# A change to a kernel

A Trainium2 kernel in raw Bass. Each change is traced through the code before it is run; then its result is given, and at the end why.

## The inputs

From the reference program:

~~~python
kernel_name = 'mk_seq_preln_d2_jaxref_r4_0e266a'
~~~

The reference program's inputs, by name, type and shape:

~~~text
L0_attn_x: float32 [1, 4096, 256]
L0_attn_Wk: float32 [64, 256]
L0_attn_Wv: float32 [64, 256]
L0_attn_Wq: float32 [64, 256]
L0_attn_fast_alpha: float32 []
L0_attn_slow_alpha: float32 []
L0_attn_nm_w1: float32 [128, 64]
L0_attn_nm_b1: float32 [128]
L0_attn_nm_w2: float32 [64, 128]
L0_attn_nm_b2: float32 [64]
L0_attn_ir_w1: float32 [64, 256]
L0_attn_ir_b1: float32 [64]
L0_attn_ir_w2: float32 [1, 64]
L0_attn_ir_b2: float32 [1]
L0_attn_pw: float32 [3, 256]
L0_attn_Wo: float32 [256, 64]
L0_attn_norm_w: float32 [64]
L0_ffn_w_router: float32 [256, 8]
L0_ffn_w1: float32 [8, 256, 1024]
L0_ffn_b1: float32 [8, 1024]
L0_ffn_w2: float32 [8, 1024, 256]
L0_ffn_b2: float32 [8, 256]
L1_attn_time_decay: float32 [256]
L1_attn_time_first: float32 [256]
L1_attn_W_tm: float32 [256, 768]
L1_attn_g1: float32 [256]
L1_attn_b1: float32 [256]
L1_attn_tmk: float32 [1, 1, 256]
L1_attn_tmv: float32 [1, 1, 256]
L1_attn_tmr: float32 [1, 1, 256]
L1_attn_W_cm: float32 [256, 1024]
L1_attn_W_cp: float32 [1024, 256]
L1_attn_g2: float32 [256]
L1_attn_b2: float32 [256]
L1_attn_cmk: float32 [1, 1, 256]
L1_attn_cmr: float32 [1, 1, 256]
L1_ffn_w1_w: float32 [1024, 256]
L1_ffn_w1_s: float32 [1024]
L1_ffn_w2_w: float32 [1024, 256]
L1_ffn_w2_s: float32 [1024]
L1_ffn_h1_w: float32 [1024, 1024]
L1_ffn_h1_s: float32 [1024]
L1_ffn_h2_w: float32 [1024, 1024]
L1_ffn_h2_s: float32 [1024]
L1_ffn_w3_w: float32 [256, 1024]
L1_ffn_w3_s: float32 [256]
~~~

## The kernel

This version passes the check below. Parts that the changes do not touch are left out, as marked.

~~~python
import concourse.bass as bass
from concourse import mybir
from contextlib import ExitStack
S, D, DS, HID, NE = 4096, 256, 64, 1024, 8
CH = 128
NC = S // CH
KT = D // 128
BT = 512
NB = S // BT
CPB = BT // CH
PJ = 3 * DS + 3
LOGIT = 0.8472978603872034
LEVELS = 7
TT = 256
# ... lines 15 to 19 left out
        self.eng, self.sem, self.done, self.here, self.at = eng, sem, 0, 0, None
# ... lines 21 to 37 left out
def build(nc, A):
    fp32, f32r, i32, u32 = mybir.dt.float32, mybir.dt.float32r, mybir.dt.int32, mybir.dt.uint32
    ALU, ACT, AX = mybir.AluOpType, mybir.ActivationFunctionType, mybir.AxisListType
    ds = bass.ds
    ctx = ExitStack()
    with ctx:
        def sem(name):
            return ctx.enter_context(nc.semaphore(name))
# ... lines 46 to 50 left out
        def bank(name):
            return ctx.enter_context(nc.psum_tensor(name, [128, 512], fp32))
# ... lines 53 to 62 left out
        def sb(name, shape, dt=fp32, to=None):
            return (to or ctx).enter_context(nc.sbuf_tensor(name, shape, dt))
        def f32(ap):
            return ap.bitcast(fp32)
        ident = sb("ident", [128, 128])
        one_m = sb("one_m", [128, 128])
        slotz = sb("slotz", [128, NC, 2], i32)
        sloty = sb("sloty", [128, NC, 2], i32)
        gate1 = sb("gate1", [128, NC])
        gate2 = sb("gate2", [128, NC])
        tiles0 = sb("tiles0", [1, NE + 1], i32)
        own0 = sb("own0", [1, NE], i32)
        small = sb("small", [128, 16, NC])
# ... lines 76 to 82 left out
        CK = WORDS // (128 * NC)
        lowb = sb("lowb", [128, CK], i32)
        px = ctx.enter_context(ExitStack())
# ... lines 86 to 91 stand in the diff
        wcat = sb("wcat", [128, KT, PJ], to=pa)
        wvT = sb("wvT", [128, KT, DS], to=pa)
        ir1T = sb("ir1T", [128, KT, DS], to=pa)
        ir2T = sb("ir2T", [DS, 1], to=pa)
# ... lines 96 to 107 stand in the diff
        zt = sb("zt", [128, 2, D], to=pa)
        zT = sb("zT", [128, KT, BT], to=pa)
        vT = sb("vT", [DS, BT], to=pa)
# ... lines 111 to 115 left out
        lam = sb("lam", [128, 2], to=pa)
        rev = sb("rev", [128, 2], to=pa)
        beta = sb("beta", [128, 2], to=pa)
# ... lines 119 to 154 stand in the diff
        XL = 4
        ld_x = [sem(f"x_loaded_{n}") for n in range(XL)]
        ld_w = sem("weights_and_scalars_loaded")
# ... lines 158 to 164 left out
        sq_rdy, sq_done = sem("sqrt_wanted"), sem("sqrt_done")
# ... lines 166 to 171 left out
        po_st, gc_ps, gc_rdy, ns_rdy, nst_ps, o_rdy, ot_ps, oT_rdy, wo_ps, x1_rdy = (
            sem("partial_output_steps"), sem("gate_columns_in_psum"), sem("gate_columns_taken"), sem("ns_ready"),
            sem("ns_back_in_psum"), sem("o_ready"), sem("oT_in_psum"), sem("oT_ready"), sem("attn_out_in_psum"),
# ... lines 175 to 177 left out
        rk_rdy, rk_ps, sl_rdy, scat = sem("mask_ready"), sem("ranks_in_psum"), sem("slots_ready"), sem("rows_scattered")
        ck_ld, ck_st = [sem1(f"check_loaded_{q}") for q in range(2)], sem1("check_taken")
        assert WORDS == NC * 128 * CK
        bulk = sem("weights_copied_and_zeros_stored")
# ... lines 182 to 187 stand in the diff
        for i in range(NB + 2):
            if i >= 2:
                n_ += 1
                VE_SQ[i - 2] = n_
            if 1 <= i < NB + 1:
                n_ += 1
                RO_SQ[i - 1] = n_
        half = [slice(m * DS, (m + 1) * DS) for m in range(2)]
# ... lines 196 to 200 left out
        def _(sp):
            for n in range(XL):
                cs = slice(n * NC // XL, (n + 1) * NC // XL)
                sp.dma_start(x_tok[:, cs, :], x_tok_d[:, cs, :]).then_inc(ld_x[n], 16)
# ... lines 205 to 213 stand in the diff
            sp.wait_ge(nu_out, 2 * NB + 2)
            sp.dma_start(raw_d, A["ffn"]).then_inc(bulk, 16)
            sp.wait_ge(consts, 2)
            for d_, a0, a1 in fills:
# ... lines 218 to 223 stand in the diff
            pool.wait_ge(sl_rdy, b + 1)
            for c in range(b * CPB, (b + 1) * CPB):
# ... lines 226 to 229 left out
        def _(pool):
            go = Steps(pool, p_st)
            go(nc.gpsimd.memset(ident[:, :], 0.0))
            nc.gpsimd.memset(one_m[:, :], 1.0)
            go(nc.gpsimd.memset(tri[:, :], 1.0))
            go(nc.gpsimd.affine_select(out=ident[:, :], in_=ident[:, :], compare_op=ALU.not_equal, fill=1.0,
# ... lines 236 to 268 left out
        def _(dve):
# ... lines 270 to 273 left out
            def ln_stats():
                for c in range(NC):
                    if c % (NC // XL) == 0:
                        dve.wait_ge(ld_x[c * XL // NC], 16)
                    last = V.bn_stats(st[:, c, :], x_tok[:, c, :])
# ... lines 279 to 282 left out
                V.tensor_scalar(small[:, T0, :], mv[:, :, 1], 1e-5, None, ALU.add).then_inc(sq_rdy, 1)
            dve.sem_inc(nu_out, 2)
# ... lines 285 to 291 stand in the diff
                go(V.tensor_scalar(beta[:, m:m + 1], al, -1.0, 1.0, ALU.mult, ALU.add))
                V.memset(pw_s[:, m, 0:1], 0.0)
                go(V.tensor_tensor_scan(pw_s[:, m, 1:129], al.broadcast_to([128, 128]), ident[:, :], 0.0,
# ... lines 295 to 300 left out
            for m in range(2):
                V.tensor_copy(maskL[:, m, 0, :], B[0][:, m * 128:(m + 1) * 128])
                V.tensor_copy(lamr[half[m], :], B[1][half[m], 128 * (m + 1):128 * (m + 2)]).then_inc(mk_cp, 1)
# ... lines 304 to 310 stand in the diff
            with dve.Fori(0, NB) as b:
                for j in range(CPB):
                    c = b * CPB + j
                    dve.wait_ge(zt_free, c + 1)
                    V.tensor_scalar(zt[:, j % 2, :], row(x_tok, c), row(mv, c)[:, 0:1],
                                    small[:, RSTD, ds(c, 1)], ALU.subtract, ALU.mult).then_inc(z_rdy, 1)
# ... lines 317 to 335 left out
            last.then_inc(sq_rdy, 1)
            dve.wait_ge(sq_done, 2)
# ... lines 338 to 355 left out
            def prepare(t, p, j):
# ... lines 357 to 360 left out
                V.tensor_scalar(KQ[:, p, j, 1, :], pr[:, pj(0)], u, None, ALU.mult).then_inc(kq_rdy, 1)
            def right_side(t, p, j):
# ... lines 363 to 369 left out
                V.tensor_scalar(X[:, p, j, 0, 1, :], pr[:, pj(DS)], beta[:, 1:2], u, ALU.mult, ALU.mult).then_inc(x_rdy, 1)
# ... lines 371 to 380 left out
            def apply(t, p, n):
                for j in range(2):
# ... lines 383 to 386 left out
                    V.tensor_tensor(x_, x_, B[2 + j][:, 0:256],
                                    ALU.subtract if n == 0 else ALU.add).then_inc(ap_rdy, 1)
            def rows_w(t, p, j):
                c = t * 2 + j
                dve.wait_ge(w_ps, c + 1)
                V.tensor_tensor(Wb[:, j, :].rearrange("p (m n) -> p m n", m=2), X[:, p, j, 0, :, :],
                                B[6][:, 0:128].rearrange("p (m n) -> p m n", m=2), ALU.subtract).then_inc(w_rdy, 1)
            def new_state(t, j):
# ... lines 395 to 403 left out
                V.tensor_scalar(k_, from_fast, by(T0), None, ALU.mult).then_inc(po_st, 1)
                V.scalar_tensor_tensor(v_, from_fast, -0.5, v_, ALU.mult, ALU.add).then_inc(po_st, 1)
                dve.wait_ge(po_st, c * 5 + 1)
                V.scalar_tensor_tensor(k_, from_slow, by(T2), k_, ALU.mult, ALU.add).then_inc(po_st, 1)
# ... lines 408 to 469 left out
            V.tensor_scalar(small[:, NG_, :], small[:, UN, :], 0.1, None, ALU.mult).then_inc(rk_rdy, 1)
            go(V.tensor_scalar(seen[:, 0, :], iota8[:, 0, :], float(S // 128), None, ALU.mult))
            def blk(b):
                return slice(b * CPB, (b + 1) * CPB)
            def neurons(b):
                q = b % 2
                dve.wait_ge(gc_rdy, b + 1)
                go(V.tensor_tensor(bN, gN[:, q, :], NU[:, b * BT:(b + 1) * BT], ALU.mult))
                first = 0.0 if b == 0 else nsT[:, 1 - q, BT - 1:BT]
                V.tensor_tensor_scan(nsT[:, q, :], aN[:, q, :], bN, first, ALU.mult, ALU.add).then_inc(ns_rdy, 1)
                dve.wait_ge(ns_rdy, b + 1)
            def outputs(b):
                q = b % 2
# ... lines 483 to 489 stand in the diff
                go(V.tensor_tensor(ts, ot[:, q, :, :], ot[:, q, :, :], ALU.mult))
                go(V.tensor_reduce(small[:, RO, blk(b)], ts, AX.X, ALU.add))
                V.tensor_scalar(small[:, RO, blk(b)], small[:, RO, blk(b)], 1.0 / DS, 1e-6, ALU.mult,
                                ALU.add).then_inc(sq_rdy, 1)
            def residual(b, wanted):
                dve.wait_ge(sq_done, wanted)
                go(V.reciprocal(small[:, RO, blk(b)], small[:, RO, blk(b)]))
# ... lines 497 to 503 stand in the diff
                for c in range(b * CPB, (b + 1) * CPB):
                    last = V.bn_stats(st[:, c, :], x_tok[:, c, :])
# ... lines 506 to 509 left out
                V.tensor_scalar(small[:, VE, blk(b)], mv[:, blk(b), 1], 1e-5, None, ALU.add).then_inc(sq_rdy, 1)
            def norm(b, wanted):
                dve.wait_ge(sq_done, wanted)
                go(V.reciprocal(small[:, RST1, blk(b)], small[:, VE, blk(b)]))
                V.scalar_tensor_tensor(small[:, NM, blk(b)], mv[:, blk(b), 0], -1.0, small[:, RST1, blk(b)],
                                       ALU.mult, ALU.mult).then_inc(z1_rdy, 1)
            bc = lambda a: a.rearrange("p (c o) -> p c o", o=1).broadcast_to([128, CPB, NE])
            three = lambda a: a.rearrange("p (c e) -> p c e", e=NE)
            def choose(b):
# ... lines 519 to 521 left out
                for n, (src, m_) in enumerate(((LGb, M1), (lg2[:, :, :], M2))):
                    go(V.tensor_reduce(small[:, m_, blk(b)], src, AX.X, ALU.max))
                    go(V.tensor_tensor(pick[:, :, :], src, bc(small[:, m_, blk(b)]), ALU.is_equal))
                    go(V.scalar_tensor_tensor(pick[:, :, :], pick[:, :, :], -64.0, iota8[:, :, :], ALU.mult, ALU.add))
                    go(V.tensor_reduce(small[:, UN, blk(b)], pick[:, :, :], AX.X, ALU.min))
                    go(V.tensor_tensor(OH[:, blk(b), n, :], pick[:, :, :], bc(small[:, UN, blk(b)]), ALU.is_equal))
                    if n == 0:
                        go(V.scalar_tensor_tensor(lg2[:, :, :], OH[:, blk(b), 0, :], -3e38, LGb, ALU.mult, ALU.add))
                V.tensor_tensor(mask[:, :, :], OH[:, blk(b), 0, :], OH[:, blk(b), 1, :], ALU.add).then_inc(rk_rdy, 1)
            def places(b):
                dve.wait_ge(rk_ps, b + 1)
                rank = B[7][:, 64:64 + CPB * NE].rearrange("p (c o e) -> p c o e", o=1, e=NE).broadcast_to([128, CPB, 2, NE])
                go(V.tensor_tensor(rkoh[:, :, :, :], OH[:, blk(b), :, :], rank, ALU.mult))
                go(V.tensor_reduce(SF[:, blk(b), :], rkoh[:, :, :, :], AX.X, ALU.add))
# ... lines 536 to 548 stand in the diff
                    norm(i - 2, VE_SQ[i - 2])
# ... lines 550 to 555 stand in the diff
            go(V.tensor_tensor(over[:, :, :], wide,
                               thr[:, :].rearrange("p (o t) -> p o t", o=1).broadcast_to([128, NE, S // TT]), ALU.is_gt))
            go(V.tensor_reduce(cnt8[:, 3, :], over[:, :, :], AX.X, ALU.add))
            go(V.tensor_scalar(cnt8[:, 3, :], cnt8[:, 3, :], float(MIN_TILES), None, ALU.max))
            go(V.tensor_tensor_scan(cnt8[:, 2, :], one_m[:, 0:NE], cnt8[:, 3, :], 0.0, ALU.mult, ALU.add))
# ... lines 561 to 588 stand in the diff
                    A_.activation(zT[:, k, :], B[k][:, :], ACT.Copy).then_inc(zT_rdy, 1)
                act.wait_ge(ti_ps, b + 1)
                A_.activation(gT[:, :], B[5][0:DS, :], ACT.Gelu, bias=b_ir1[:, :]).then_inc(gT_rdy, 1)
                act.wait_ge(hd_ps, b + 1)
                A_.activation(hT[:, :], B[6][:, :], ACT.Gelu, bias=b_nm1[:, :]).then_inc(hd_rdy, 1)
            act.wait_ge(sq_rdy, 2)
            A_.activation(small[:, RK, :], small[:, RK, :], ACT.Sqrt)
            A_.activation(small[:, RQ, :], small[:, RQ, :], ACT.Sqrt)
            A_.activation(small[:, P0:P0 + 3, :], small[:, P0:P0 + 3, :], ACT.Exp).then_inc(sq_done, 1)
            def transposed(t, p, j):
                act.wait_ge(kqt_ps, t * 2 + (j + 1))
                A_.activation(KQT[:, p, j, 0:3, :], B[4 + j][:, 0:384].rearrange("p (a n) -> p a n", a=3),
                              ACT.Copy).then_inc(kqt_rdy, 1)
            def square(t, p, n):
                for j in range(2):
                    act.wait_ge(sq_ps, t * (2 * LEVELS - 2) + (2 * n + j + 1))
                    src = B[j][:, :].rearrange("p (a n) -> p a n", a=4)
                    if n < LEVELS - 2:
                        A_.activation(L[:, p, j, (n + 1) % 2, :, :], src, ACT.Copy).then_inc(sq_cp, 1)
                    else:
                        A_.activation(L[:, p, j, (n + 1) % 2, 1::2, :], src[:, 1::2, :], ACT.Copy).then_inc(sq_cp, 1)
            def yt(t):
                act.wait_ge(yt_ps, t + 1)
                A_.activation(YT[:, :, :], B[7][:, 0:256].rearrange("p (j n) -> p j n", j=2),
                              ACT.Copy).then_inc(yt_rdy, 1)
# ... lines 614 to 631 left out
            def gates(b):
                q = b % 2
                act.wait_ge(gc_ps, b + 1)
                if b >= 2:
                    act.wait_ge(ns_rdy, b - 1)
                A_.activation(aN[:, q, :], B[0][0:DS, :], ACT.Copy, bias=1.0, scale=-1.0)
                A_.activation(gN[:, q, :], B[0][0:DS, :], ACT.Copy).then_inc(gc_rdy, 1)
            def root(s_, b, n):
                act.wait_ge(sq_rdy, n)
                A_.activation(small[:, s_, blk(b)], small[:, s_, blk(b)], ACT.Sqrt).then_inc(sq_done, 1)
            def out_columns(b):
# ... lines 643 to 649 stand in the diff
                    last = A_.activation(Z1[:, c, :], x_tok[:, c, :], ACT.Identity, bias=small[:, NM, c:c + 1],
                                         scale=small[:, RST1, c:c + 1])
                last.then_inc(z1_rdy, 1)
            def columns(b):
                act.wait_ge(z1_ps, b + 1)
                if b >= 1:
                    act.wait_ge(lg_ps, b)
# ... lines 657 to 675 stand in the diff
        @block.tensor
        def _(pe):
            T = nc.tensor
            I_ = ident[:, :]
            pe.sem_inc(zt_free, 2)
            pe.wait_ge(mk_rdy, 2)
            for m in range(2):
                T.transpose(B[0][:, m * 128:(m + 1) * 128], maskL[:, m, 1, :], I_)
                T.matmul(B[1][:, m:m + 1], pw_s[0:1, m, 1:129], one_m[0:1, 0:1], start=True, stop=True)
# ... lines 685 to 691 stand in the diff
                    for k in range(KT):
                        last = T.transpose(B[k][:, j * CH:(j + 1) * CH], zt[:, j % 2, k * 128:(k + 1) * 128], I_)
                    last.then_inc(zt_free, 1)
# ... lines 695 to 709 left out
                T.matmul(B[6][:, :], nm1T[:, :], vT[:, :], start=True, stop=True).then_inc(hd_ps, 1)
# ... lines 711 to 714 left out
                T.matmul(B[4][0:DS, :], nm2T[:, :], hT[:, :], start=True, stop=True).then_inc(nu_ps, 1)
# ... lines 716 to 807 left out
            def gate_columns(b):
                if b == 0:
                    pe.wait_ge(rk_rdy, 1)
                else:
                    pe.wait_ge(gc_rdy, b)
                for j in range(CPB):
                    c = b * CPB + j
                    last = T.matmul(B[0][0:DS, j * CH:(j + 1) * CH], small[:, NG_, c:c + 1].broadcast_to([128, DS]), I_,
# ... lines 816 to 840 stand in the diff
                pe.wait_ge(z1_rdy, 2 * b + 2)
                if b >= 1:
                    pe.wait_ge(z1T_rdy, b)
                for j in range(CPB):
                    for k in range(KT):
                        last = T.transpose(B[5 + k][:, j * CH:(j + 1) * CH], Z1[:, b * CPB + j, k * 128:(k + 1) * 128], I_)
                last.then_inc(z1_ps, 1)
# ... lines 848 to 854 stand in the diff
                                        start=(k == 0), stop=(k == KT - 1))
                last.then_inc(lg_ps, 1)
            def ranks(b):
                pe.wait_ge(rk_rdy, b + 2)
                out = lambda c: B[7][:, 64 + c * NE:64 + CPB * NE].rearrange("p (c e) -> p c e", e=NE)
                T.matmul(out(0), tri[:, :], mask[:, :, :], start=True, stop=False)
                T.matmul(out(0), one_m[:, :], seen[:, b % 2:b % 2 + 1, :].broadcast_to([128, CPB, NE]), start=False, stop=False)
                for c in range(CPB - 1):
                    last = T.matmul(out(c + 1), one_m[:, :], mask[:, c:c + 1, :].broadcast_to([128, CPB - 1 - c, NE]),
                                    start=False, stop=c == CPB - 2)
# ... lines 865 to 883 stand in the diff
        pa.close()
        pb = ctx.enter_context(ExitStack())
# ... lines 886 to 893 stand in the diff
        b2s = sb("b2s", [128, NE, D], to=pb)
        xg = sb("xg", [128, 2, D], to=pb)
        xT = [sb(f"xT{h}", [128, KT, TT], f32r, to=pb) for h in "hl"]
# ... lines 897 to 904 stand in the diff
                                                    sem("down_in_psum"), sem("y_ready"), sem("y_stored"))
        hs_free = sem("h_pair_read")
# ... lines 907 to 923 left out
        def _(sp):
            sp.dma_start(b1s[:, :], A["b1T"]).then_inc(eb_ld, 16)
            for e in range(NE):
                sp.dma_start(b2s[:, e, :], A["b2"][e:e + 1, :].broadcast_to([128, D])).then_inc(eb_ld, 16)
            def weights(e):
                sp.wait_ge(ew_free, e + 1)
                sp.dma_start(st1[:, :, :], w1_d[e]).then_inc(ew_ld, 16)
                sp.dma_start(st2[:, :, :], w2_d[e]).then_inc(ew_ld, 16)
            def rows(e, t0, i):
# ... lines 933 to 939 stand in the diff
                own = sp.value_load(own0[0:1, e:e + 1], min_val=MIN_TILES, max_val=S // TT)
                rows(e, t0, 0)
                if e + 1 < NE:
                    weights(e + 1)
# ... lines 944 to 947 left out
            sp.dma_start(xg[:, :, :], z1_d[0:TT, :].rearrange("(j p) d -> p j d", p=128)).then_inc(xg_ld, 16)
        @block.gpsimd
        def _(pool):
            go = Steps(pool, p_st2)
            scatter(pool, NB - 1)
            def split(e, q):
                pool.wait_ge(ew_ld, e * 32 + 32)
                pool.wait_ge(ex_done, e + 1)
# ... lines 956 to 959 left out
                nc.gpsimd.tensor_tensor(w2s[q][1][:, :, :], st2[:, :, :], f32(w2s[q][0][:, :, :]),
                                        ALU.subtract).then_inc(ew_rdy, 1)
                pool.wait_ge(ew_rdy, e + 1)
                pool.sem_inc(ew_free, 1)
# ... lines 964 to 966 left out
        def _(pe):
            T = nc.tensor
            pe.sem_inc(xt_ps, 1)
            pe.sem_inc(ex_done, 2)
# ... lines 971 to 977 left out
            def up(e, t):
                pe.wait_ge(ew_rdy, e + 1)
# ... lines 980 to 1000 left out
            def step(e, t, before, start):
                up(e, t)
                rows_T(t + 1)
                if not start:
                    down(before, t)
                    if before < e:
                        pe.drain().then_inc(ex_done, 1)
# ... lines 1008 to 1037 left out
        def _(dve):
# ... lines 1039 to 1042 left out
            dve.sem_inc(ew_free, 1)
            go = steps.on(dve)
            for e in range(1):
                dve.wait_ge(ew_ld, e * 32 + 32)
                for st_, w in ((st1, w1s[e]), (st2, w2s[e])):
                    go(V.tensor_copy(w[0][:, :, :], st_[:, :, :]))
                V.tensor_tensor(w1s[e][1][:, :, :], st1[:, :, :], f32(w1s[e][0][:, :, :]), ALU.subtract)
# ... lines 1050 to 1055 stand in the diff
                src = B[4][:, :].rearrange("p (k n) -> p k n", k=KT)
                V.tensor_copy(xT[0][:, :, :], src).then_inc(x_st, 1)
                dve.wait_ge(x_st, n + 1)
                V.tensor_tensor(xT[1][:, :, :], src, f32(xT[0][:, :, :]), ALU.subtract).then_inc(xT_rdy, 1)
            def y(e, n):
                dve.wait_ge(y_out, n * 16 + 16)
                for j in range(2):
                    dve.wait_ge(dn_ps, n * 2 + (j + 1))
                    V.tensor_tensor(yt[:, j, :], B[5 + j][:, 0:D], b2s[:, e, :], ALU.add).then_inc(y_rdy, 1)
            def step(e, t, before, start):
                rows_split(t + 1)
                for m in range(0, KH, 2):
# ... lines 1068 to 1077 left out
                    V.tensor_tensor(hs[1][:, m:m + 2, :], h32[:, m:m + 2, :], f32(hs[0][:, m:m + 2, :]),
                                    ALU.subtract).then_inc(h_rdy, 1)
# ... lines 1080 to 1086 left out
        KH = HID // 128
# ... lines 1088 to 1132 left out
        def _(sp):
            for n, v in enumerate(("time_decay", "time_first", "tmk", "tmv", "tmr", "g1", "b1v", "g2", "b2v", "cmk", "cmr")):
                sp.dma_start(vec[:, n, :], A[v]).then_inc(v_ld, 16)
            sp.dma_start(wst, byk(A["W_tm"])).then_inc(wt_ld, 16)
            sp.dma_start(tmr_, A["tm"].rearrange("(o n) -> o n", o=1).broadcast_to([128, 3 * D])).then_inc(wt_ld, 16)
# ... lines 1138 to 1143 left out
        def _(pool):
            P = nc.gpsimd
            def gather(c):
                for n, g in enumerate((g1, g2)):
                    pool.indirect_dma_start(g[:, c % NG, :], None, ym_d,
                                            bass.IndirectOffsetOnAxis(sloty[:, c, n:n + 1].bitcast(u32), 0)).then_inc(g_ld[c % NG], 16)
            for c in range(NG):
                gather(c)
            pool.dma_start(cst[:, :].rearrange("p (k n) -> p k n", k=KT), byk(A["W_cm"])).then_inc(cw_ld, 16)
# ... lines 1153 to 1155 left out
            for n, w in enumerate((wcm, wcp)):
# ... lines 1157 to 1160 left out
                P.tensor_tensor(flat[1], cst[:, :], f32(flat[0]), ALU.subtract).then_inc(cw_rdy, 1)
                pool.wait_ge(cw_rdy, n + 1)
                if n == 0:
                    pool.dma_start(cst[:, :].rearrange("p (k n) -> p k n", k=KH),
                                   A["W_cp"].rearrange("(k p) n -> p k n", p=128)).then_inc(cw_ld, 16)
        VE1, R1, VE2, R2, NM1, NM2 = 0, 1, 2, 3, 4, 5
        @block.vector
        def _(dve):
# ... lines 1169 to 1184 left out
            V.tensor_tensor(wtm[1][:, :, :], wst, f32(wtm[0][:, :, :]), ALU.subtract).then_inc(wts_rdy, 1)
# ... lines 1186 to 1190 left out
            def variances(b):
# ... lines 1192 to 1210 left out
                V.tensor_scalar(small[:, VE2, cs], small[:, VE2, cs], 1e-5, None, ALU.add).then_inc(sq_rdy, 1)
            def scales(b):
                cs = slice(b * CPB, (b + 1) * CPB)
                dve.wait_ge(sq_done, SQ + b + 1)
# ... lines 1215 to 1220 left out
            def low_part(b):
                dve.wait_ge(a3_hi, b + 1)
                V.tensor_tensor(a3s[1][:, :, :], a3[:, :, :], f32(a3s[0][:, :, :]), ALU.subtract).then_inc(a3_rdy, 1)
            def exponents(b):
# ... lines 1225 to 1231 left out
                V.tensor_tensor(E0, prev(MX), now(MX), ALU.subtract).then_inc(e_rdy, 1)
                V.tensor_tensor(E1, K_, now(MX), ALU.subtract).then_inc(e_rdy, 1)
# ... lines 1234 to 1295 left out
        def _(act):
# ... lines 1297 to 1302 left out
            def roots(b):
                act.wait_ge(sq_rdy, SQ + b + 1)
                cs = slice(b * CPB, (b + 1) * CPB)
                A_.activation(small[:, VE1, cs], small[:, VE1, cs], ACT.Sqrt)
                A_.activation(small[:, VE2, cs], small[:, VE2, cs], ACT.Sqrt).then_inc(sq_done, 1)
# ... lines 1308 to 1317 left out
            def inner(b):
# ... lines 1319 to 1326 left out
                A_.activation(a3s[0][:, :, :], a3[:, :, :], ACT.Copy).then_inc(a3_hi, 1)
            def columns(b):
                p = b % 2
                if b >= 2:
                    act.wait_ge(xa_rdy, b - 1)
                for k in range(KT):
                    if b == 0:
                        A_.activation(Z2[:, 0, k, 0:1], B[2 + k][:, 0:1], ACT.Copy)
                    A_.activation(Z2[:, p, k, 1:BT + 1], B[2 + k][:, :], ACT.Copy)
                if b >= 1:
                    last = A_.activation(Z2[:, p, :, 0:1], Z2[:, 1 - p, :, BT:BT + 1], ACT.Copy)
                else:
                    last = A_.activation(sc8[:, 4:5], sc8[:, 3:4], ACT.Copy)
                last.then_inc(zt_rdy, 1)
                act.wait_ge(xt_ps2, b + 1)
                for k in range(KT):
                    last = A_.activation(x2T[:, p, k, :], B[k][:, :], ACT.Copy)
                last.then_inc(xT_cp, 1)
# ... lines 1345 to 1350 left out
            def gates(b):
                act.wait_ge(km_ps, b * 3 + 3)
                for k in range(KT):
                    last = A_.activation(kvr[:, b % 2, 2, k, :], B[k][:, :], ACT.Sigmoid)
                last.then_inc(km_out, 1)
# ... lines 1356 to 1364 left out
            def weights(b):
                act.wait_ge(mn_rdy, b + 1)
                A_.activation(tmp[:, 4, :, :], tmp[:, 4, :, :], ACT.Exp, scale=-1.0)
                A_.activation(tmp[:, 3, :, :], tmp[:, 3, :, :], ACT.Exp).then_inc(mn_exp, 1)
# ... lines 1369 to 1402 left out
        def _(pe):
            T = nc.tensor
# ... lines 1405 to 1450 left out
        KH = HID // 128
# ... lines 1452 to 1475 left out
        def _(sp):
            xa, sx, x3 = byk(xa_d), byk(sx_d), byk(x3_d)
            def load(b, q, first=False):
                sp.dma_start(IN[:, q, 0, :, :], xa[:, :, ds(b * BT, BT)]).then_inc(cin_ld[q], 16)
                if first:
                    sp.dma_start(IN[:, q, 1, :, 1:BT], xa[:, :, 0:BT - 1]).then_inc(cin_ld[q], 16)
                    with nc.allow_non_contiguous_dma(reason="one column of 256 channels"):
                        sp.dma_start(IN[:, q, 1, :, 0:1], xa[:, :, S - 1:S]).then_inc(cin_ld[q], 16)
# ... lines 1484 to 1506 left out
        def _(dve):
# ... lines 1508 to 1513 left out
            def centre(b, q):
                dve.wait_ge(mean_ps, b + 1)
                V.tensor_tensor(IN[:, q, 0, :, :], IN[:, q, 0, :, :], one(B[0][:, :]), ALU.subtract).then_inc(xc_rdy, 1)
            def scale(b, q):
# ... lines 1518 to 1532 left out
                V.tensor_tensor(XNs[1][:, :, :], XN[:, :, :], f32(XNs[0][:, :, :]), ALU.subtract).then_inc(xn_rdy, 1)
            def low(b, m):
                i = m // 2
                dve.wait_ge(kk_hi, b * (KH // 2) + (i + 1))
                V.tensor_tensor(kh[1][:, m:m + 2, :], kq[:, i % 2, :, :], f32(kh[0][:, m:m + 2, :]),
                                ALU.subtract).then_inc(kk_rdy, 1)
# ... lines 1539 to 1586 left out
        def _(act):
# ... lines 1588 to 1591 left out
            def gate(b, q, first=False):
# ... lines 1593 to 1597 left out
                A_.activation(XNs[0][:, :, :], XN[:, :, :], ACT.Copy).then_inc(xn_hi, 1)
# ... lines 1599 to 1603 left out
            def turn(b, q, more=True):
                for m in range(0, KH, 2):
                    act.wait_ge(kq_sq, b * (KH // 2) + (m // 2 + 1))
                    A_.activation(kh[0][:, m:m + 2, :], kq[:, (m // 2) % 2, :, :], ACT.Copy).then_inc(kk_hi, 1)
# ... lines 1608 to 1678 left out
        fw_ld = {n: sem("ffn_loaded_" + n) for n in ("w1", "h1", "h2", "w3")}
# ... lines 1680 to 1692 left out
        def _(sp):
            sp.wait_ge(bulk, BULK)
            sp.dma_start(scl[:, :], A["scales"]).then_inc(sc_ld, 16)
# ... lines 1696 to 1700 left out
            def store(b):
                sp.wait_ge(o_rdy2, b + 1)
                sp.dma_start(byk(A["out"])[:, :, ds(b * BT, BT)], outb[:, :, :]).then_inc(o_out, 16)
# ... lines 1704 to 1712 left out
        def _(dve):
# ... lines 1714 to 1723 left out
            def split(dst, m):
                src = gq[:, m % 4:m % 4 + 2, :]
                go(V.tensor_copy(dst[0][:, m:m + 2, :], src))
                V.tensor_tensor(dst[1][:, m:m + 2, :], src, f32(dst[0][:, m:m + 2, :]), ALU.subtract).then_inc(h_spl, 1)
            def centre(b, q):
                dve.wait_ge(m2_ps, b + 1)
                V.tensor_tensor(xc[:, :, :], x3i[:, q, :, :], one(B[0][:, :]), ALU.subtract).then_inc(c2_rdy, 1)
            def scale(b):
# ... lines 1732 to 1735 left out
                V.tensor_tensor(fT[1][:, :, :], xc[:, :, :], f32(fT[0][:, :, :]), ALU.subtract).then_inc(f_rdy2, 1)
# ... lines 1737 to 1780 left out
        def _(act):
# ... lines 1782 to 1793 left out
            def gated(b):
                for m in range(KH):
                    act.wait_ge(bk_ps, b * (3 * KH) + (m + 1))
                    act.wait_ge(h_spl, b * HS + (2 + (m - 4) // 2 + 1))
                    A_.activation(gq[:, m % 4, :], B[2 + 2 * (m % 3)][:, :], ACT.Silu,
                                  scale=scl[:, off["w1"] + m:off["w1"] + m + 1]).then_inc(a_rdy, 1)
# ... lines 1800 to 1826 left out
        def _(pe):
            T = nc.tensor
# ... lines 1829 to 1844 left out
            def blocks(exact):
# ... lines 1846 to 1852 left out
                def gated(b):
                    pe.wait_ge(f_rdy2, b + 1)
                    pe.wait_ge(fw_ld["w1"], 32)
# ... lines 1856 to 1916 left out
def layout(I):
# ... lines 1918 to 1937 left out
    col = lambda n: g("L1_ffn_" + n).reshape(-1, 128).T
# ... lines 1939 to 1941 left out
def kernel(**inputs):
# ... lines 1943 to 1947 left out
    arrays, A = {}, {}
    for name, a in layout(inputs).items():
        arrays[f"in_{name}_dram"] = a
        A[name] = nc.dram_tensor(f"in_{name}_dram", a.shape, _mybir.dt.from_np(a.dtype), kind="ExternalInput").ap()
    A["out"] = nc.dram_tensor("out_0_dram", (D, S), _mybir.dt.float32, kind="ExternalOutput").ap()
# ... lines 1953 to 1955 left out
~~~

## The check

Each version is built for the chip and then run in the instruction-level simulator with its race detector on. The run must end, and the outputs must be finite and agree with the reference within bounds. A version can fail by a data race, a semaphore race, a deadlock, NaN or inf, wrong values, a read of memory that it has not written, or a refusal by the build. The simulator fills memory that was never written with NaN and refuses most reads of bytes that still belong to an earlier tile.

## Change 1, to the kernel above

~~~diff
--- before.py
+++ after.py
@@ -86,6 +86,13 @@
         x_tok = sb("x_tok", [128, NC, D], to=px)
         pz = ctx.enter_context(ExitStack())
         Z1 = sb("Z1", [128, NC, 256], to=pz)
+        st1 = sb("st1", [128, KT, HID], to=pz)
+        st2 = sb("st2", [128, HID // 128, D], to=pz)
+        OH = sb("OH", [128, NC, 2, NE], to=pz)
+        SF = sb("SF", [128, NC, 2], to=pz)
+        LG = sb("LG", [128, NC, NE], to=pz)
+        cnt8 = sb("cnt8", [128, 4, NE], to=pz)
+        iota8 = sb("iota8", [128, CPB, NE], to=pz)
         pa = ctx.enter_context(ExitStack())
         PR = sb("PR", [128, NC, 200], to=pa)
         NU = sb("NU", [DS, S], to=pa)
@@ -96,12 +103,12 @@
         nm1T = sb("nm1T", [DS, 2 * DS], to=pa)
         nm2T = sb("nm2T", [2 * DS, DS], to=pa)
         wroT = sb("wroT", [128, KT, NE], to=pa)
-        woT = sb("woT", [DS, D], to=pa)
-        woN = sb("woN", [DS, D], to=pa)
+        woT = sb("woT", [2 * DS, D], to=pa)
+        woN = sb("woN", [2 * DS, D], to=pa)
         b_ir1 = sb("b_ir1", [DS, 1], to=pa)
         b_nm1 = sb("b_nm1", [2 * DS, 1], to=pa)
         b_nm2 = sb("b_nm2", [DS, 1], to=pa)
-        normw = sb("normw", [DS, 1], to=pa)
+        normw = sb("normw", [2 * DS, 1], to=pa)
         scal = sb("scal", [128, 4], to=pa)
         st = sb("st", [128, NC, 6], to=pa)
         mv = sb("mv", [128, NC, 2], to=pa)
@@ -119,36 +126,33 @@
         blam = sb("blam", [128, 2], to=pa)
         alC = sb("alC", [128, 2], to=pa)
         state = sb("state", [128, 2, DS], to=pa)
-        KQ = sb("KQ", [128, 2, 2, 4, DS], to=pa)
+        st2f = st2[:, :, :].rearrange("p k d -> p (k d)")
+        KQT = st1[:, :, :].rearrange("p k n -> p (k n)").rearrange("p (a b c n) -> p a b c n", a=2, b=2, c=4)
+        KQ = st2f[:, 0:1024].rearrange("p (a b c n) -> p a b c n", a=2, b=2, c=4)
+        X = st2f[:, 1024:2048].rearrange("p (a b c d n) -> p a b c d n", a=2, b=2, c=2, d=2)
         KR = sb("KR", [128, 2, 2, 2, DS], to=pa)
-        KQT = sb("KQT", [128, 2, 2, 4, 128], to=pa)
-        X = sb("X", [128, 2, 2, 2, 2, DS], to=pa)
         L = sb("L", [128, 2, 2, 2, 4, 128], to=pa)
         QM = sb("QM", [128, 2, 2, 2, 128], to=pa)
         YT = sb("YT", [128, 2, 128], to=pa)
         lamr = sb("lamr", [128, 128], to=pa)
         Wb = sb("Wb", [128, 2, 128], to=pa)
         Lv = L[:, :, :, :, :, :].rearrange("p a b c d e -> p (a b c d e)")
+        oT2 = Lv[:, 7 * BT:7 * BT + 256].rearrange("p (q n) -> p q n", q=2)
         aN, gN, nsT = (Lv[0:DS, n * 2 * BT:(n + 1) * 2 * BT].rearrange("p (q n) -> p q n", q=2) for n in range(3))
-        bN, oT = (Lv[0:DS, 6 * BT + n * BT:7 * BT + n * BT] for n in range(2))
-        LG = sb("LG", [128, NC, NE], to=pa)
+        bN = Lv[0:DS, 6 * BT:7 * BT]
         big = sb("big", [128, NC, DS], to=pa)
         ot = big[:, 0:2 * CPB, :].rearrange("p (q c) d -> p q c d", q=2)
         ts = big[:, 2 * CPB:3 * CPB, :]
-        OH = sb("OH", [128, NC, 2, NE], to=pa)
-        SF = sb("SF", [128, NC, 2], to=pa)
         lg2 = sb("lg2", [128, CPB, NE], to=pa)
         pick = sb("pick", [128, CPB, NE], to=pa)
         mask = sb("mask", [128, CPB, NE], to=pa)
         rkoh = sb("rkoh", [128, CPB, 2, NE], to=pa)
         seen = sb("seen", [128, 2, NE], to=pa)
         iota_i = sb("iota_i", [128, CPB, NE], i32, to=pa)
-        iota8 = sb("iota8", [128, CPB, NE], to=pa)
         thr_i = sb("thr_i", [128, S // TT], i32, to=pa)
         thr = sb("thr", [128, S // TT], to=pa)
         over = sb("over", [128, NE, S // TT], to=pa)
         tri = sb("tri", [128, 128], to=pa)
-        cnt8 = sb("cnt8", [128, 4, NE], to=pa)
         ckb = sb("ckb", [128, 2, CK], i32, to=pa)
         zero = sb("zero", [128, 4 * D], to=pa)
         B = [bank(f"bank{i}") for i in range(8)]
@@ -182,6 +186,7 @@
         YF = 2 + MT_FULL
         fills = ((z1_d, 0, NE * S // 512), (ym_d, YF * TT // 512, (MT + 2) * TT // 512))
         BULK = 16 * (1 + sum(a1 - a0 for _, a0, a1 in fills))
+        ew_ld = sem("expert_weights_loaded")
         x_rdy, lq_rdy, mk_cp = sem1("right_side_ready"), sem1("decayed_q_ready"), sem1("decay_rows_ready")
         zt_free, mk_rdy, mk_ps = sem1("z_buffer_free"), sem1("masks_ready"), sem1("mask_transposes_in_psum")
         RO_SQ, VE_SQ, n_ = {}, {}, 2
@@ -205,9 +210,9 @@
             col = lambda a: a.rearrange("(p o) -> p o", o=1)
             for dst, src in ((wcat, A["wcatT"]), (wvT, A["wvT"]), (ir1T, A["ir1T"]), (wroT, A["wroT"])):
                 sp.dma_start(dst[:, :, :], src.rearrange("(k p) n -> p k n", p=128)).then_inc(ld_w, 16)
-            for dst, src in ((ir2T, A["ir2T"]), (nm1T, A["nm1T"]), (nm2T, A["nm2T"]), (woT, A["woT"]),
+            for dst, src in ((ir2T, A["ir2T"]), (nm1T, A["nm1T"]), (nm2T, A["nm2T"]), (woT[0:DS, :], A["woT"]), (woT[DS:2 * DS, :], A["woT"]),
                              (b_ir1, col(A["ir_b1"])), (b_nm1, col(A["nm_b1"])), (b_nm2, col(A["nm_b2"])),
-                             (normw, col(A["norm_w"]))):
+                             (normw[0:DS, :], col(A["norm_w"])), (normw[DS:2 * DS, :], col(A["norm_w"]))):
                 sp.dma_start(dst[:, :], src).then_inc(ld_w, 16)
             for n, a in enumerate((A["fast_alpha"], A["slow_alpha"], A["ir_b2"])):
                 sp.dma_start(scal[:, n:n + 1], a.rearrange("(o n) -> o n", o=1).broadcast_to([128, 1])).then_inc(ld_w, 16)
@@ -218,6 +223,9 @@
                 v = d_.rearrange("(a p r) d -> a p (r d)", p=128, r=4)
                 for a in range(a0, a1):
                     sp.dma_start(v[a], zero[:, :]).then_inc(bulk, 16)
+            sp.wait_ge(rk_rdy, 1)
+            sp.dma_start(st1[:, :, :], A["w1"].rearrange("e (k p) n -> e p k n", p=128)[0]).then_inc(ew_ld, 16)
+            sp.dma_start(st2[:, :, :], A["w2"].rearrange("e (k p) n -> e p k n", p=128)[0]).then_inc(ew_ld, 16)
         RSTD, RK, RQ, US, P0, P1, P2, UN, QKD, RO, IMP, T0, T1, T2, T3, RST1 = range(16)
         NG_, VE, NM, M1, M2 = IMP, RK, RQ, P0, P1
         def scatter(pool, b):
@@ -285,7 +293,7 @@
             dve.sem_inc(pj_out, 2)
             V.memset(lowb[:, :], 0).then_inc(ck_st, 2)
             ln_stats()
-            dve.wait_ge(ld_w, 16 * 15)
+            dve.wait_ge(ld_w, 16 * 17)
             dve.wait_ge(consts, 2)
             for m in range(2):
                 al = scal[:, m:m + 1]
@@ -304,7 +312,7 @@
                 go(V.tensor_copy(lam[:, m:m + 1], B[1][:, m:m + 1]))
                 V.tensor_scalar(alC[:, m:m + 1], B[1][:, 2 + m:3 + m], scal[:, m:m + 1], None, ALU.mult)
                 go(V.tensor_tensor(blam[:, m:m + 1], beta[:, m:m + 1], lam[:, m:m + 1], ALU.mult))
-            dve.wait_ge(ld_w, 16 * 15)
+            dve.wait_ge(ld_w, 16 * 17)
             go(V.tensor_scalar(woN[:, :], woT[:, :], normw[:, :], None, ALU.mult))
             dve.wait_ge(sq_done, 1)
             go(V.reciprocal(small[:, RSTD, :], small[:, T0, :]))
@@ -483,7 +491,7 @@
                 dve.wait_ge(nst_ps, b + 1)
                 for j in range(CPB):
                     c = b * CPB + j
-                    last = V.scalar_tensor_tensor(ot[:, q, j, :], B[1][:, j * DS:(j + 1) * DS], small[:, P2, c:c + 1],
+                    last = V.scalar_tensor_tensor(ot[:, q, j, :], B[1][:, (4 * q + j) * DS:(4 * q + j + 1) * DS], small[:, P2, c:c + 1],
                                                   PR[:, c, pj(0)], ALU.mult, ALU.add)
                 last.then_inc(o_rdy, 1)
                 dve.wait_ge(o_rdy, b + 1)
@@ -497,7 +505,7 @@
                 dve.wait_ge(wo_ps, b + 1)
                 for j in range(CPB):
                     c = b * CPB + j
-                    last = V.scalar_tensor_tensor(x_tok[:, c, :], B[3 + j // 2][:, (j % 2) * D:(j % 2 + 1) * D],
+                    last = V.scalar_tensor_tensor(x_tok[:, c, :], B[3 + j % 2][:, (j // 2) * D:(j // 2 + 1) * D],
                                                   small[:, RO, c:c + 1], x_tok[:, c, :], ALU.mult, ALU.add)
                 last.then_inc(x1_rdy, 1)
                 dve.wait_ge(x1_rdy, b + 1)
@@ -536,13 +544,19 @@
                 V.tensor_copy(slotz[:, blk(b), :], SF[:, blk(b), :]).then_inc(sl_rdy, 1)
                 go(V.tensor_reduce(cnt8[:, 0, :], mask[:, :, :].rearrange("p c e -> p e c"), AX.X, ALU.add))
                 go(V.tensor_tensor(seen[:, (b + 1) % 2, :], seen[:, b % 2, :], cnt8[:, 0, :], ALU.add))
+            def exponents_of_gates():
+                every = small[:, M1, :].rearrange("p (c o) -> p c o", o=1).broadcast_to([128, NC, NE])
+                V.tensor_tensor(small[:, M2, :], small[:, M2, :], small[:, M1, :], ALU.subtract)
+                V.tensor_tensor(LG[:, :, :], LG[:, :, :], every, ALU.subtract).then_inc(sq_rdy, 1)
             for i in range(NB + 4):
-                if i >= 4:
-                    places(i - 4)
                 if i < NB:
                     neurons(i)
                 if 2 <= i < NB + 2:
                     residual(i - 2, RO_SQ[i - 2])
+                if i == NB + 3:
+                    exponents_of_gates()
+                if i >= 4:
+                    places(i - 4)
                 if 1 <= i < NB + 1:
                     outputs(i - 1)
                 if 2 <= i < NB + 2:
@@ -550,6 +564,10 @@
                 if 3 <= i < NB + 3:
                     choose(i - 3)
             dve.sem_inc(rk_rdy, 1)
+            dve.wait_ge(sq_done, 3 + 2 * NB)
+            go(V.tensor_reduce(small[:, T2, :], LG[:, :, :], AX.X, ALU.add))
+            go(V.reciprocal(gate1[:, :], small[:, T2, :]))
+            V.tensor_tensor(gate2[:, :], gate1[:, :], small[:, M2, :], ALU.mult)
             dve.wait_ge(rk_ps, NB + 1)
             go(V.scalar_tensor_tensor(cnt8[:, 0, :], iota8[:, 0, :], -float(S), B[7][:, 0:NE], ALU.mult, ALU.add))
             wide = cnt8[:, 0, :].rearrange("p (e o) -> p e o", o=1).broadcast_to([128, NE, S // TT])
@@ -561,28 +579,12 @@
             V.memset(tiles0[:, 0:1], 0)
             V.tensor_copy(own0[:, :], cnt8[0:1, 3, :])
             V.tensor_copy(tiles0[0:1, 1:NE + 1], cnt8[0:1, 2, :])
-            go(V.tensor_tensor(cnt8[:, 1, :], cnt8[:, 2, :], cnt8[:, 3, :], ALU.subtract))
-            go(V.tensor_scalar(cnt8[:, 1, :], cnt8[:, 1, :], 2.0, float(TT), ALU.add, ALU.mult))
-            go(V.scalar_tensor_tensor(cnt8[:, 1, :], iota8[:, 0, :], -float(S), cnt8[:, 1, :], ALU.mult, ALU.add))
-            oh = OH[:, :, :, :].rearrange("p c n e -> p (c n) e")
-            go(V.tensor_tensor(oh, oh, cnt8[:, 1, :].rearrange("p (o e) -> p o e", o=1).broadcast_to([128, 2 * NC, NE]), ALU.mult))
-            go(V.tensor_reduce(small[:, T0:T0 + 2, :].rearrange("p a c -> p (a c)"), oh, AX.X, ALU.add))
-            sf = SF[:, :, :].rearrange("p c n -> p (c n)")
-            go(V.tensor_tensor(sf, sf, small[:, T0:T0 + 2, :].rearrange("p a c -> p (a c)"), ALU.add))
-            go(V.tensor_copy(sloty[:, :, :].rearrange("p c n -> p (c n)"), sf))
-            all_ = lambda a: a.rearrange("p (c o) -> p c o", o=1).broadcast_to([128, NC, NE])
-            go(V.tensor_tensor(small[:, M2, :], small[:, M2, :], small[:, M1, :], ALU.subtract))
-            V.tensor_tensor(LG[:, :, :], LG[:, :, :], all_(small[:, M1, :]), ALU.subtract).then_inc(sq_rdy, 1)
-            dve.wait_ge(sq_done, 3 + 2 * NB)
-            go(V.tensor_reduce(small[:, T2, :], LG[:, :, :], AX.X, ALU.add))
-            go(V.reciprocal(gate1[:, :], small[:, T2, :]))
-            go(V.tensor_tensor(gate2[:, :], gate1[:, :], small[:, M2, :], ALU.mult))
         @block.scalar
         def _(act):
             A_ = nc.scalar
             act.wait_ge(sq_rdy, 1)
             A_.activation(small[:, T0, :], small[:, T0, :], ACT.Sqrt).then_inc(sq_done, 1)
-            act.wait_ge(ld_w, 16 * 15)
+            act.wait_ge(ld_w, 16 * 17)
             with act.Fori(0, NB) as b:
                 act.wait_ge(zt_free, b * CPB + (CPB + 2))
                 for k in range(KT):
@@ -643,7 +645,7 @@
                 act.wait_ge(ot_ps, b + 1)
                 if b >= 1:
                     act.wait_ge(wo_ps, b)
-                A_.activation(oT, B[2][0:DS, :], ACT.Copy).then_inc(oT_rdy, 1)
+                A_.activation(oT2, B[2][:, 0:256].rearrange("p (q n) -> p q n", q=2), ACT.Copy).then_inc(oT_rdy, 1)
             def rows(b):
                 act.wait_ge(z1_rdy, 2 * b + 1)
                 for c in range(b * CPB, (b + 1) * CPB):
@@ -657,19 +659,19 @@
                 for k in range(KT):
                     last = A_.activation(zT[:, k, :], B[5 + k][:, :], ACT.Copy)
                 last.then_inc(z1T_rdy, 1)
+            gates(0)
             for i in range(NB + 3):
-                if i == 0:
-                    gates(0)
+                if i >= 3:
+                    columns(i - 3)
                 if i + 1 < NB:
                     gates(i + 1)
                 if 2 <= i < NB + 2:
                     root(VE, i - 2, VE_SQ[i - 2])
                 if 1 <= i < NB + 1:
+                    root(RO, i - 1, RO_SQ[i - 1])
                     out_columns(i - 1)
-                    root(RO, i - 1, RO_SQ[i - 1])
                 if 2 <= i < NB + 2:
                     rows(i - 2)
-                    columns(i - 2)
             act.wait_ge(sq_rdy, 3 + 2 * NB)
             A_.activation(small[:, M2, :], small[:, M2, :], ACT.Exp)
             A_.activation(LG[:, :, :], LG[:, :, :], ACT.Exp).then_inc(sq_done, 1)
@@ -685,7 +687,7 @@
                 T.matmul(B[1][:, 128 * (m + 1):128 * (m + 2)], one_m[0:1, :], pw_s[0:1, m, 1:129], start=True, stop=True)
                 last = T.matmul(B[1][:, 2 + m:3 + m], one_m[0:1, :], pw_s[0:1, m, 128:129], start=True, stop=True)
             last.then_inc(mk_ps, 1)
-            pe.wait_ge(ld_w, 16 * 15)
+            pe.wait_ge(ld_w, 16 * 17)
             with pe.Fori(0, NB) as b:
                 for j in range(CPB):
                     pe.wait_ge(z_rdy, b * CPB + (j + 1))
@@ -816,25 +818,27 @@
                                     start=True, stop=True)
                 last.then_inc(gc_ps, 1)
             def neuron_back(b):
+                q = b % 2
                 pe.wait_ge(ns_rdy, b + 1)
-                if b >= 1:
-                    pe.wait_ge(o_rdy, b)
+                if b >= 2:
+                    pe.wait_ge(o_rdy, b - 1)
                 for j in range(CPB):
-                    last = T.matmul(B[1][:, j * DS:(j + 1) * DS], nsT[:, b % 2, j * CH:(j + 1) * CH], ident[0:DS, 0:DS],
-                                    start=True, stop=True)
+                    last = T.matmul(B[1][:, (4 * q + j) * DS:(4 * q + j + 1) * DS], nsT[:, q, j * CH:(j + 1) * CH],
+                                    ident[0:DS, 0:DS], start=True, stop=True)
                 last.then_inc(nst_ps, 1)
             def output(b):
                 pe.wait_ge(o_rdy, b + 1)
                 if b >= 1:
                     pe.wait_ge(oT_rdy, b)
-                for j in range(CPB):
-                    last = T.matmul(B[2][0:DS, j * CH:(j + 1) * CH], ot[:, b % 2, j, :], I_, start=True, stop=True)
+                for j in range(0, CPB, 2):
+                    last = T.transpose(B[2][:, j * DS:j * DS + 128], ot[:, b % 2, j:j + 2, :].rearrange("p c d -> p (c d)"), I_)
                 last.then_inc(ot_ps, 1)
                 pe.wait_ge(oT_rdy, b + 1)
                 if b >= 1:
                     pe.wait_ge(x1_rdy, b)
                 for j in range(CPB):
-                    last = T.matmul(B[3 + j // 2][:, (j % 2) * D:(j % 2 + 1) * D], oT[:, j * CH:(j + 1) * CH], woN[:, :],
+                    h = half[j % 2]
+                    last = T.matmul(B[3 + j % 2][:, (j // 2) * D:(j // 2 + 1) * D], oT2[h, j // 2, :], woN[h, :],
                                     start=True, stop=True)
                 last.then_inc(wo_ps, 1)
             def z1_columns(b):
@@ -848,7 +852,7 @@
             def logits(b):
                 pe.wait_ge(z1T_rdy, b + 1)
                 if b >= 1:
-                    pe.wait_ge(sl_rdy, b)
+                    pe.wait_ge(rk_rdy, b + 1)
                 for j in range(CPB):
                     for k in range(KT):
                         last = T.matmul(B[7][:, j * NE:(j + 1) * NE], zT[:, k, j * CH:(j + 1) * CH], wroT[:, k, :],
@@ -865,19 +869,19 @@
                 last.then_inc(rk_ps, 1)
             gate_columns(0)
             gate_columns(1)
-            for i in range(NB + 3):
-                if i >= 3:
-                    logits(i - 3)
+            for i in range(NB + 4):
+                if i >= 4:
+                    ranks(i - 4)
+                if 3 <= i < NB + 3:
+                    z1_columns(i - 3)
                 if i < NB:
                     neuron_back(i)
+                if i + 2 < NB:
+                    gate_columns(i + 2)
+                if 3 <= i < NB + 3:
+                    logits(i - 3)
                 if 1 <= i < NB + 1:
                     output(i - 1)
-                if i + 2 < NB:
-                    gate_columns(i + 2)
-                if 2 <= i < NB + 2:
-                    z1_columns(i - 2)
-                if i >= 3:
-                    ranks(i - 3)
             pe.wait_ge(rk_rdy, NB + 2)
             T.matmul(B[7][:, 0:NE], one_m[:, :], seen[:, NB % 2, :], start=True, stop=True).then_inc(rk_ps, 1)
         pblk.close()
@@ -886,8 +890,6 @@
         KH = HID // 128
         w1_d = A["w1"].rearrange("e (k p) n -> e p k n", p=128)
         w2_d = A["w2"].rearrange("e (k p) n -> e p k n", p=128)
-        st1 = sb("st1", [128, KT, HID], to=pb)
-        st2 = sb("st2", [128, KH, D], to=pb)
         w1s = [[sb(f"w1_{q}{h}", [128, KT, HID], f32r, to=pb) for h in "hl"] for q in range(2)]
         w2s = [[sb(f"w2_{q}{h}", [128, KH, D], f32r, to=pb) for h in "hl"] for q in range(2)]
         b1s = sb("b1s", [128, NE * KH], to=pb)
@@ -897,8 +899,7 @@
         h32 = sb("h32", [128, KH, TT], to=pb)
         hs = [sb(f"hs{h}", [128, KH, TT], f32r, to=pb) for h in "hl"]
         yt = sb("yt", [128, 2, D], to=pb)
-        ew_ld, ew_free, ew_rdy, ex_done = (sem("expert_weights_loaded"), sem("expert_stage_free"),
-                                           sem("expert_weights_split"), sem("expert_done"))
+        ew_free, ew_rdy, ex_done = (sem("expert_stage_free"), sem("expert_weights_split"), sem("expert_done"))
         eb_ld, xg_ld, xt_ps, xT_rdy = (sem("expert_biases_loaded"), sem("rows_loaded"), sem("rows_T_in_psum"),
                                        sem("rows_T_split"))
         up_ps, h_act, h_rdy, dn_ps, y_rdy, y_out = (sem("up_in_psum"), sem("gelu_done"), sem("h_split"),
@@ -933,7 +934,6 @@
                 sp.wait_ge(xt_ps, t0 + i + 1)
                 sp.dma_start(xg[:, :, :], z1_d[ds(i * TT + e * S, TT), :].rearrange("(j p) d -> p j d", p=128))\
                   .then_inc(xg_ld, 16)
-            weights(0)
             sp.wait_ge(scat, 16 * 2 * NC)
             for e in range(NE):
                 t0 = sp.value_load(tiles0[0:1, e:e + 1], min_val=MIN_TILES * e, max_val=MT - MIN_TILES * (NE - e))
@@ -1050,6 +1050,15 @@
                 V.tensor_tensor(w2s[e][1][:, :, :], st2[:, :, :], f32(w2s[e][0][:, :, :]), ALU.subtract).then_inc(ew_rdy, 1)
                 dve.wait_ge(ew_rdy, e + 1)
                 dve.sem_inc(ew_free, 1)
+            go(V.tensor_tensor(cnt8[:, 1, :], cnt8[:, 2, :], cnt8[:, 3, :], ALU.subtract))
+            go(V.tensor_scalar(cnt8[:, 1, :], cnt8[:, 1, :], 2.0, float(TT), ALU.add, ALU.mult))
+            go(V.scalar_tensor_tensor(cnt8[:, 1, :], iota8[:, 0, :], -float(S), cnt8[:, 1, :], ALU.mult, ALU.add))
+            oh = OH[:, :, :, :].rearrange("p c n e -> p (c n) e")
+            go(V.tensor_tensor(oh, oh, cnt8[:, 1, :].rearrange("p (o e) -> p o e", o=1).broadcast_to([128, 2 * NC, NE]), ALU.mult))
+            go(V.tensor_reduce(small[:, T0:T0 + 2, :].rearrange("p a c -> p (a c)"), oh, AX.X, ALU.add))
+            sf = SF[:, :, :].rearrange("p c n -> p (c n)")
+            go(V.tensor_tensor(sf, sf, small[:, T0:T0 + 2, :].rearrange("p a c -> p (a c)"), ALU.add))
+            go(V.tensor_copy(sloty[:, :, :].rearrange("p c n -> p (c n)"), sf))
             dve.wait_ge(eb_ld, 16 * (NE + 1))
             def rows_split(n):
                 dve.wait_ge(xt_ps, n + 2)
~~~

### Trace

1. The hunks, in order.
- st1, st2, OH, SF, LG, cnt8 and iota8 move into `pz`.
- woT, woN and normw widen to 128 partitions.
- KQT becomes a view of st1; KQ and X become views of st2. `oT2` replaces oT.
- `ew_ld` is created earlier. The `ld_w` waits go from 15 to 17 transfers. SP loads expert 0 after `rk_rdy` 1.
- B[1] is used in two halves by parity. B[3]/B[4] are chosen by `j % 2`.
- DVE, ACT and PE loops are reordered. Gate exponentials move earlier; the sloty arithmetic moves to the expert block.
- Output transposes are paired in B[2]. `logits` waits on `rk_rdy` instead of `sl_rdy`.
- `weights(0)` and the old st1/st2 allocations are removed.

2. Load counts. The first loop has 4 transfers, the second now 10, the scalar loop 3. Total 17, so `16 * 17` is every load. Both halves of woT and normw are written before the DVE product.

3. Space. KQ, KQT and X leave 4 + 8 + 4 KiB in phase A, and st1/st2 bring 16 KiB, so growth is tiny. In the expert phase OH, SF, LG, cnt8 and iota8 add about 3.5 KiB. Printed large tensors include x_tok 32, Z1 32, staging 16, w1s 32, w2s 32, b2s 8, xg 2, xT 4, h32 8, hs 16 and yt 2 KiB, these in all 184 KiB. With 3.5 KiB and a few small tensors this stays below about 208 KiB, though lines 76 to 82 are omitted.

4. Staging overlay. KQT is 2*2*4*128 = 2048 elements, exactly st1. KQ takes 0:1024 and X 1024:2048 of st2. Does the SP load overwrite a live operand? It waits on `rk_rdy` 1, which DVE raises after the recurrence and its final elementwise work. The last PE reads feed results DVE consumes, but the last trips are in omitted lines; nothing printed contradicts it. In the expert block `ew_ld` already heads for 32, DVE waits for 32, and weights(1) waits for `ew_free` 2, given by the initial increment plus the one after the split. Removing `weights(0)` loses no needed wait.

5. Output projection. For j=0 the transpose writes B[2] columns 0:128, for j=2 columns 128:256. Chunk parity chooses partitions 0:64 or 64:128. `oT2[h, j // 2, :]` and `woN[h, :]` start on the same partition. Chunks 0,1,2,3 go to B[3] low, B[4] low, B[3] high, B[4] high; the residual reads the same places. Different row tiles use different banks, which respects the collision rule between row tiles. `oT2` ends at 3584+256 = 3840 of 4096 elements.

6. Gate counts and deadlock. `sq_rdy` gets 2 first, then 2*NB, then one from `exponents_of_gates` at i=11. The final choose ran at i=10, so M1, M2 and LG are complete. ACT waits for 19 and DVE for 19 in `sq_done`. For i=3, PE z1_columns(0) needs rows(0), which ACT issued at i=2; ACT columns(0) then frees logits(0). DVE choose(0) at i=3 permits ranks(0) at PE i=4, and places(0) is at DVE i=4. At i=11 ranks(7) meets places(7). No cycle appears. ROOT order VE(i-2), RO(i-1) agrees with the DVE increments.

7. Mask and seen. choose(b+1) follows places(b), whose `rk_ps` wait covers ranks(b)'s reading of mask. places(b-1) updates seen before choose(b) raises the count ranks(b) needs. Those buffers stay ordered.

8. Moved sloty work. cnt8, OH, SF and iota8 survive in `pz`; each dependent operation is wrapped in `go`. small T0:T0+2 has no competing printed use, and gathers come in a later block. This closes.

9. B[1]. Can PE write while DVE reads? `neuron_back(b)` now has `if b >= 2: pe.wait_ge(o_rdy, b - 1)`. For b=1 it writes columns 256:512 after `ns_rdy` 2. DVE raises that in neurons(1), then enters outputs(0), waiting only for `nst_ps` 1, and reads columns 0:256. PE may write B[1] at that time. Nothing makes outputs(0) wait for neuron_back(1), or the reverse. For b=4, neuron_back(4) needs outputs(2), while outputs(3) needs only neuron_back(3): again unordered. For b=7 the pair is neuron_back(7) and outputs(6). Do intervening waits help? residual(b-2) waits for `wo_ps` b-1, from PE output(b-2), issued before neuron_back(b); places(b-4) waits for `rk_ps`, likewise earlier PE work. Neither orders the pair. The bytes differ, but the Trainium skill's PSUM page says a TensorE write and VectorE access in the same bank and quadrant at once collide, even at disjoint columns.

10. B[7]. The old `logits(b)` waited for `sl_rdy` b, hence for places(b-1) to read ranks. It now waits for `rk_rdy` b+1, raised by choose(b-1). For b=1, PE ranks(0) comes first at i=4; DVE places(0) reads columns 64:96 after `rk_ps` 1. PE logits(1) writes columns 0:32 after `z1T_rdy` 2 and `rk_rdy` 2, neither of which requires places(0). neuron_back(4) needs neurons(4), which precedes places(0). So this second pair also shares bank 7 and all quadrants without an order. For b=7, logits(7) and places(6) repeat it. Byte overwrites are safe: ranks(b) waits for choose(b), which follows places(b-1).

11. Is accumulation damaged? Each logits pair and the ranks group are contiguous on PE, and MATMULs run in program order, so no group is interrupted. Values would be right absent collision.

12. Weighing. Counts, addresses, space and loop waits hold up. The forecast is a PSUM bank conflict, first at B[1] between neuron_back(1) and outputs(0), with B[7] behind it. The uncertainty is whether the particular timings, or byte-only tracking, let the disjoint columns through.

Verdict before the run: it fails with a data race (chance of passing: 39 in 100).

### Result

The version failed with a data race.

~~~text
PsumBankConflict: PSUM bank conflict (core 0): DVE READ(bank1) and the earlier PE WRITE(bank1) both use PSUM bank 1, partitions 0-31, and nothing orders them: the earlier instruction is PE instruction #1772 and engine DVE is only synchronized with PE instructions through #1764.
Prior Instruction I-3363 :  PE Matmult out=[dt.float32@bank1_set+448:[[512, 128], [1, 64]]] in=[dt.float32@ident_set:[[128, 64], [1, 64]], dt.float32@L_set+2944:[[4096, 64], [1, 128]]] start_tensor_calc=True stop_tensor_calc=True tile_size=(64, 128) tile_position=(0, 0)  update:S[ns_back_in_psum]++1
Current Instruction I-1531 : DVE TensorScalarPtr wait:S[ns_back_in_psum]>=1 out=[dt.float32@big_set:[[2048, 128], [1, 64]]] in=[dt.float32@bank1_set:[[512, 128], [1, 64]], dt.float32@small_set+192:[[512, 128], [1, 1]], dt.float32@PR_set:[[6400, 128], [1, 64]]] op0=AluOpType.mult reverse0=False op1=AluOpType.add reverse1=False apply_transpose=False is_tensor_scalar_addr=False is_scalar_tensor_tensor=True is_tensor_tensor_scan=False negate_second_output=False 
~~~

## Trying a fix

Step 9 found it: bank1_set+448 is (4 * 1 + 3) * DS, the last matmul of neuron_back(1); DVE's wait ns_back_in_psum>=1 and column 0 mark outputs(0). A repair needs `o_rdy` b here. Step 10's bank 7 slip, mended alike, needs `sl_rdy` b before `logits(b)`.

~~~diff
--- before.py
+++ after.py
@@ -821,6 +821,6 @@
                 q = b % 2
                 pe.wait_ge(ns_rdy, b + 1)
-                if b >= 2:
-                    pe.wait_ge(o_rdy, b - 1)
+                if b >= 1:
+                    pe.wait_ge(o_rdy, b)
                 for j in range(CPB):
                     last = T.matmul(B[1][:, (4 * q + j) * DS:(4 * q + j + 1) * DS], nsT[:, q, j * CH:(j + 1) * CH],
@@ -853,5 +853,5 @@
                 pe.wait_ge(z1T_rdy, b + 1)
                 if b >= 1:
-                    pe.wait_ge(rk_rdy, b + 1)
+                    pe.wait_ge(sl_rdy, b)
                 for j in range(CPB):
                     for k in range(KT):
~~~

Each PE write into bank 1 or 7 now follows the last DVE read there. The reordered loops permit both waits: outputs(i-1) needs only neuron_back(i-1), output(i-2) and ranks(i-4), all earlier on PE, and places(b-1) needs ranks(b-1), issued before logits(b). Since places(b-1) follows choose(b-1), the dropped `rk_rdy` wait is covered. What remains is a fault hidden behind this one, chiefly the staging overlay, whose last readers stand in left-out lines. Chance of passing: 86 in 100.

The patched version passed the check.

The run confirms that both waits clear the check without deadlock; nothing was run on a chip. The patch cures the fault and gives up the overlap of `neuron_back(b)` with `outputs(b - 1)`, so the halves of `B[1]` serve nothing. "needs only" is false: `outputs(i-1)` also needs `gate_columns(i)`, through `neurons(i)`, likewise earlier. "A repair needs `o_rdy` b" is too strict: for `b` from 1 to 7, a wait in `outputs(b - 1)` for `nst_ps` at `b + 1` would order the pair the other way round. That was not run. No run tested the `sl_rdy` hunk alone; with `o_rdy` restored, it adds order for `logits(5)` to `logits(7)`.

## Why change 1 failed

The deciding rule covers a whole PSUM bank and quadrant: a TensorE write and a VectorE read there need an order even when their columns differ. The Trainium skill's page on PSUM states it. Before the change, `if b >= 1: pe.wait_ge(o_rdy, b)` protected bank 1 and `pe.wait_ge(sl_rdy, b)` protected bank 7.

On a chip, overlapping accesses raise `PSUM_COLLISION`, and the read mostly returns wrong data, even on disjoint columns. The chip case was not run.

The trace in hindsight. Step 9 decided it: it names the pair, the weakened wait and the rule on disjoint columns. Steps 2, 5 and 6 hold: the load count 17, the 3840 of 4096 elements and the count 19 recompute correctly. Step 12's doubt about byte-only tracking is settled: the checker tracks the bank. Step 10's bank 7 pair follows from the printed waits, but no message named it. Step 4 leaned on left-out lines for the last reads of the staging views, and step 3 on left-out tensors; the patched version keeps both arrangements and passed.

To carry over. When a change double-buffers a PSUM result inside one bank and relaxes the producer's wait, check that a wait, or a chain of waits, still orders the TensorE write against every access that VectorE or ScalarE makes to the other half, because disjoint columns of one bank and quadrant still collide.
